# A change to a kernel

A Trainium2 kernel in raw Bass. Each change is traced through the code before it is run; then its result is given, and at the end why.

## The inputs

From the reference program:

~~~python
kernel_name = 'mk_dlrm_tower_d1_rec_r8_e80de9'
~~~

The reference program's inputs, by name, type and shape:

~~~text
dense_ctx: float32 [1024, 16]
ids: int32 [1024, 32]
tbl_0: float32 [125000, 64]
tbl_1: float32 [125000, 64]
tbl_2: float32 [1000, 64]
tbl_3: float32 [1000, 64]
tbl_4: float32 [1250, 64]
tbl_5: float32 [125000, 64]
tbl_6: float32 [12500, 64]
tbl_7: float32 [1250, 64]
tbl_8: float32 [1250, 64]
tbl_9: float32 [1000, 64]
tbl_10: float32 [12500, 64]
tbl_11: float32 [1250, 64]
tbl_12: float32 [1250, 64]
tbl_13: float32 [1000, 64]
tbl_14: float32 [1000, 64]
tbl_15: float32 [1000, 64]
tbl_16: float32 [1250, 64]
tbl_17: float32 [12500, 64]
tbl_18: float32 [1000, 64]
tbl_19: float32 [1250, 64]
tbl_20: float32 [12500, 64]
tbl_21: float32 [1000, 64]
tbl_22: float32 [12500, 64]
tbl_23: float32 [1000, 64]
tbl_24: float32 [1250, 64]
tbl_25: float32 [1000, 64]
tbl_26: float32 [1000, 64]
tbl_27: float32 [12500, 64]
tbl_28: float32 [1000, 64]
tbl_29: float32 [1250, 64]
tbl_30: float32 [1000, 64]
tbl_31: float32 [1000, 64]
W_top1: float32 [544, 512]
b_top1: float32 [512]
W_top2: float32 [512, 256]
b_top2: float32 [256]
W_top3: float32 [256, 1]
L0_rec_kernels: float32 [496, 64, 64]
~~~

## The kernel

This version passes the check below.

~~~python
import concourse.bass as bass
from concourse import mybir
from contextlib import ExitStack
PART = 128
B = 1024
F = 32
D = 64
NF = F // 2
DENSE = 16
H1, H2 = 512, 256
HB = 512
HALVES = B // HB
BT = HB // PART
GROUP = 4
ROWS = 32
PER_Z = GROUP * (ROWS // 2)
DENSE_ROW = 8
def tile_order():
    order = []
    for i in range(F - 2, -1, -1):
        ms = list(range((i + 1) // 2, NF))
        order += [(i, m) for m in (ms if i % 2 else ms[::-1])]
    return order
TILES = tile_order()
UNITS = len(TILES) // 2
for _u in range(UNITS):
    if TILES[2 * _u][1] > TILES[2 * _u + 1][1]:
        TILES[2 * _u], TILES[2 * _u + 1] = TILES[2 * _u + 1], TILES[2 * _u]
Z_TILES = len(TILES) // PER_Z + 1
K_COLS = len(TILES) * PART
K_CHUNK = 1024
K_CHUNKS = K_COLS // K_CHUNK
TILES_A_CHUNK = K_CHUNK // PART
def z_row(t):
    g = t // GROUP
    return t // PER_Z, ROWS * (t % GROUP) + 2 * (g % (ROWS // 2))
def build(nc, ids, tables, kmat, dense_t, w1, b1, w2, b2, w3, out):
    fp32, fp32r, i32 = mybir.dt.float32, mybir.dt.float32r, mybir.dt.int32
    ALU, ACT = mybir.AluOpType, mybir.ActivationFunctionType
    T_SLOTS = 3
    P_SLOTS = 4
    X_SLOTS = 4
    XA_SLOTS = 4
    K_SLOTS = 2
    PAIR_ROWS = 2 * D
    N1, N2 = H1 // PART, H2 // PART
    z_dram = nc.dram_tensor("z_scratch", (Z_TILES, PART, B), fp32, kind="Internal").ap()
    with ExitStack() as ctx:
        def sb(name, shape, dt=fp32):
            return ctx.enter_context(nc.sbuf_tensor(name, shape, dt))
        def sem(name):
            return ctx.enter_context(nc.semaphore(name))
        k_split = sb("k_split", [PART, K_COLS], fp32r)
        x2 = sb("x2", [PART, NF, HB])
        k_raw = sb("k_raw", [PART, K_SLOTS, K_CHUNK])
        prod = sb("prod", [PART, P_SLOTS, 2 * HB])
        x_high = sb("x_high", [PART, XA_SLOTS, HB], fp32r)
        x_low = sb("x_low", [PART, XA_SLOTS, HB], fp32r)
        x_nat = sb("x_nat", [PART, X_SLOTS, BT, PAIR_ROWS])
        z_out = sb("z_out", [PART, HB])
        ids_all = sb("ids_all", [PART, HALVES * BT * F], i32)
        ids_now = sb("ids_now", [PART, BT * F], i32)
        ident = sb("ident", [PART, PART])
        SEL0 = ROWS - 2
        select = sb("select", [PART, SEL0 + ROWS])
        b1_sb = sb("b1_sb", [PART, N1])
        b2_sb = sb("b2_sb", [PART, N2])
        w3_sb = sb("w3_sb", [PART, N2])
        t_ps = ctx.enter_context(nc.psum_tensor("t_ps", [PART, T_SLOTS, 2 * HB], fp32))
        z_ps = ctx.enter_context(nc.psum_tensor("z_ps", [PART, HB], fp32))
        xt_ps = ctx.enter_context(nc.psum_tensor("xt_ps", [PART, HB], fp32))
        w1_sb = x_nat[:, :, :, :].rearrange("p s b c -> p (s b c)").rearrange("p (k n) -> p k n", n=H1)
        w1_last_sb = k_raw[:, 0, 0:H1]
        w2_sb = k_raw[:, 1, 0:N1 * H2]
        h1_sb = prod[:, :, :].rearrange("p s (t b) -> p (s t) b", b=HB)
        h2_sb = x2[:, 0:HALVES * N2, :]
        y_sb = x2[0:1, HALVES * N2:HALVES * N2 + HALVES, :]
        def parts(at, n):
            return k_split[:, at:at + n], k_split[:, at + n:at + 2 * n]
        at_z = 2 * Z_TILES * H1
        at_w2 = at_z + 2 * HALVES * Z_TILES * HB
        at_h1 = at_w2 + 2 * N1 * H2
        w1_parts = [parts(2 * k * H1, H1) for k in range(Z_TILES)]
        z_parts = [[parts(at_z + 2 * (hb * Z_TILES + k) * HB, HB) for k in range(Z_TILES)] for hb in range(HALVES)]
        w2_parts = parts(at_w2, N1 * H2)
        h1_parts = [parts(at_h1 + 2 * q * HB, HB) for q in range(HALVES * N1)]
        MLP_COLS = at_h1 + 2 * HALVES * N1 * HB
        s_small = sem("small_loaded")
        s_kraw = [sem(f"k_raw_loaded{n}") for n in range(K_SLOTS)]
        s_khigh = sem("k_high_ready")
        s_klow = sem("k_low_ready")
        s_const = sem("constants_ready")
        s_ids = sem("ids_now_ready")
        s_pairs = sem("pool_went_on")
        s_gather = [sem(f"gathered{n}") for n in range(X_SLOTS)]
        s_xt = sem("x_transposed")
        s_x2 = sem("x2_ready")
        s_xhigh = sem("x_high_ready")
        s_xlow = sem("x_low_ready")
        s_xsplit = sem("x_split_ready")
        s_t = sem("t_ready")
        s_prod = sem("prod_ready")
        s_sum = sem("sums_done")
        s_xsum = sem("x_sums_done")
        s_zout = sem("z_out_ready")
        s_zstore = sem("z_stored")
        s_weights = sem("weights_loaded")
        s_zload = [sem(f"z_loaded{hb}") for hb in range(HALVES)]
        s_high = sem("mlp_operands_high")
        s_low = sem("mlp_operands_low")
        s_h1high = sem("h1_high")
        s_h1low = sem("h1_low")
        s_layer = sem("layer_outputs_in_psum")
        s_act = sem("layer_outputs_in_sbuf")
        s_out = sem("out_stored")
        def count(h, per_half, n):
            return h * per_half + (per_half + n)
        GATHERED = 16 * 2 * BT
        ZSTORE_CREDIT = 16
        SUMS = len(TILES) // GROUP
        SUMS_A_Z = PER_Z // GROUP
        SPLITS = F - 1
        LAST_Z = Z_TILES - 1
        units_until = {i: max(n for n, (j, _) in enumerate(TILES) if j == i) // 2 + 1 for i in range(F - 1)}
        first_unit = {i: min(n for n, (j, _) in enumerate(TILES) if j == i) // 2 for i in range(F - 1)}
        plan = []
        prepared, summed = F, 0
        def prepare_feature():
            nonlocal prepared
            plan.append(("K", F - prepared))
            prepared -= 1
            if prepared % 2:
                plan.append(("pair", prepared // 2))
            if prepared < F - 1:
                plan.append(("split", prepared))
        for u in range(UNITS):
            i_now = min(TILES[2 * u][0], TILES[2 * u + 1][0])
            while prepared > i_now:
                prepare_feature()
            plan.append(("unit", u))
            while prepared > max(0, i_now - (XA_SLOTS - 1)):
                prepare_feature()
            if u % 2 == 1 and u >= 3:
                plan.append(("sum", summed))
                summed += 1
            if u == first_unit[0]:
                plan.append(("embedding sums", 0))
        while summed < SUMS:
            plan.append(("sum", summed))
            summed += 1
        z_order = []
        for what, n in plan:
            if what == "sum" and n % SUMS_A_Z == SUMS_A_Z - 1:
                z_order.append(n // SUMS_A_Z)
            elif what == "embedding sums":
                z_order.append(LAST_Z)
        Z_KEPT = z_order[-1]
        z_loads = [(0, zt) for zt in z_order] + [(1, zt) for zt in z_order[:-1]]
        z_slot = {key: NF - 1 - n for n, key in enumerate(z_loads)}
        def own_rows(i):
            return (slice(0, D), slice(D, PART)) if i % 2 == 0 else (slice(D, PART), slice(0, D))
        def x2_free(m):
            return max(u for u in range(UNITS) if m in (TILES[2 * u][1], TILES[2 * u + 1][1])) + 1
        def z_raw(hb, zt):
            return x2[:, z_slot[hb, zt], :] if (hb, zt) in z_slot else z_out[:, :]
        SPLIT = [x for zt in z_order for x in (("w1", 0, zt), ("z", 0, zt))]
        SPLIT += [("w2", 0, 0)] + [("z", 1, zt) for zt in z_order]
        def split_operands(kind, hb, k):
            if kind == "w1":
                return (w1_sb[:, k, :] if k < LAST_Z else w1_last_sb), w1_parts[k]
            if kind == "w2":
                return w2_sb, w2_parts
            return z_raw(hb, k), z_parts[hb][k]
        LAYERS = [(1, hb, n) for hb in range(HALVES) for n in range(N1)]
        LAYERS += [(2, hb, n) for hb in range(HALVES) for n in range(N2)]
        LAYERS += [(3, hb, 0) for hb in range(HALVES)]
        BANKS = 2 * T_SLOTS + 2
        def bank(q):
            q = q % BANKS
            return t_ps[:, q // 2, q % 2 * HB:q % 2 * HB + HB] if q < 2 * T_SLOTS else (z_ps, xt_ps)[q % 2][:, :]
        block = ctx.enter_context(nc.Block())
        @block.sync
        def _(sp):
            sp.dma_start(ids_all[:, :], ids).then_inc(s_small, 16)
            sp.dma_start(b1_sb[:, :], b1).then_inc(s_small, 16)
            sp.dma_start(b2_sb[:, :], b2).then_inc(s_small, 16)
            sp.dma_start(w3_sb[:, :], w3).then_inc(s_zstore, 16)
            def load_k(chunk, slot):
                for half in range(2):
                    sp.dma_start(k_raw[D * half:D * half + D, slot, :], chunk).then_inc(s_kraw[slot], 16)
            for slot in range(K_SLOTS):
                load_k(kmat[slot], slot)
            rounds, left = K_CHUNKS // K_SLOTS, K_CHUNKS % K_SLOTS
            with sp.Fori(1, rounds) as r:
                for slot in range(K_SLOTS):
                    sp.wait_ge(s_klow, r * K_SLOTS + (slot + 1 - K_SLOTS))
                    load_k(kmat[bass.ds(r * K_SLOTS + slot, 1)].rearrange("c p n -> (c p) n"), slot)
            for slot in range(left):
                sp.wait_ge(s_klow, (rounds - 1) * K_SLOTS + slot + 1)
                load_k(kmat[rounds * K_SLOTS + slot], slot)
            sp.wait_ge(s_klow, K_CHUNKS)
            sp.dma_start(w1_last_sb, w1[:, LAST_Z]).then_inc(s_weights, 16)
            sp.dma_start(w2_sb, w2).then_inc(s_weights, 16)
            sp.wait_ge(s_xt, count(HALVES, NF, 0))
            sp.dma_start(w1_sb[:, 0:LAST_Z], w1[:, 0:LAST_Z]).then_inc(s_weights, 16)
            sp.wait_ge(s_act, len(LAYERS))
            sp.dma_start(out, y_sb).then_inc(s_out, 16)
            sp.wait_ge(s_out, 16)
        @block.gpsimd
        def _(pool):
            nc.gpsimd.memset(ident[:, :], 0.0).then_inc(s_const, 1)
            nc.gpsimd.memset(select[:, :], 0.0).then_inc(s_const, 1)
            pool.wait_ge(s_small, 48)
            nc.gpsimd.tensor_copy(ids_now[:, :], ids_all[:, 0:BT * F]).then_inc(s_ids, 1)
            pool.wait_ge(s_const, 2)
            nc.gpsimd.affine_select(out=ident[:, :], in_=ident[:, :], compare_op=ALU.not_equal, fill=1.0,
                                    base=0, pattern=[[-1, PART]], channel_multiplier=1).then_inc(s_const, 1)
            pool.wait_ge(s_const, 3)
            nc.gpsimd.memset(select[0:D, SEL0:SEL0 + 1], 1.0).then_inc(s_const, 1)
            pool.wait_ge(s_const, 4)
            nc.gpsimd.memset(select[D:PART, SEL0 + 1:SEL0 + 2], 1.0).then_inc(s_const, 1)
            pool.sem_inc(s_xt, NF)
            pool.sem_inc(s_x2, NF)
            pool.sem_inc(s_t, UNITS)
            pool.sem_inc(s_prod, UNITS)
            pool.sem_inc(s_sum, SUMS)
            pool.sem_inc(s_xsum, 1)
            pool.sem_inc(s_zout, Z_TILES)
            with pool.Fori(0, HALVES) as h:
                pool.wait_ge(s_ids, h + 1)
                pool.sem_inc(s_pairs, 1)
                for n in range(NF):
                    m, slot = NF - 1 - n, n % X_SLOTS
                    pool.wait_ge(s_xt, count(h, NF, n + 1 - X_SLOTS))
                    pool.sem_inc(s_pairs, 1)
                    for r in (1, 0):
                        f = 2 * m + r
                        for bt in range(BT):
                            nc.gpsimd.indirect_dma_start(
                                x_nat[:, slot, bt, D * r:D * r + D], None, tables[f],
                                bass.IndirectOffsetOnAxis(ap=ids_now[:, bt * F + f:bt * F + f + 1], axis=0),
                            ).then_inc(s_gather[slot], 16)
                for slot in range(X_SLOTS):
                    pool.wait_ge(s_gather[slot], (h + 1) * (GATHERED * NF // X_SLOTS))
                    pool.sem_inc(s_pairs, 1)
                nc.gpsimd.tensor_copy(ids_now[:, :], ids_all[:, bass.ds((HALVES - 1 - h) * (BT * F), BT * F)])\
                    .then_inc(s_ids, 1)
            pool.wait_ge(s_xsum, count(HALVES, 1, 0))
            for hb, zt in z_loads:
                m = z_slot[hb, zt]
                pool.wait_ge(s_prod, count(HALVES - 1, UNITS, x2_free(m)))
                pool.wait_ge(s_zstore, 16 * (hb * Z_TILES + z_order.index(zt) + 1) + ZSTORE_CREDIT)
                src = z_dram[zt][:, hb * HB:hb * HB + HB]
                if zt < LAST_Z:
                    pool.dma_start(x2[:, m, :], src).then_inc(s_zload[hb], 16)
                else:
                    lo, hi = DENSE_ROW, DENSE_ROW + DENSE
                    pool.dma_start(x2[0:lo, m, :], src[0:lo, :]).then_inc(s_zload[hb], 16)
                    pool.dma_start(x2[lo:hi, m, :], dense_t[:, hb * HB:hb * HB + HB]).then_inc(s_zload[hb], 16)
                    pool.dma_start(x2[hi:PART, m, :], src[hi:PART, :]).then_inc(s_zload[hb], 16)
        @block.scalar
        def _(act):
            with act.Fori(0, HALVES) as h:
                def pair(m):
                    act.wait_ge(s_xt, count(h, NF, NF - m))
                    act.wait_ge(s_prod, count(h, UNITS, x2_free(m) - UNITS))
                    if m == NF - 1:
                        act.wait_ge(s_xsum, count(h, 1, 0))
                    nc.scalar.copy(x2[:, m, :], xt_ps[:, :]).then_inc(s_x2, 1)
                def high_part(i):
                    own, other = own_rows(i)
                    act.wait_ge(s_x2, count(h, NF, NF - i // 2))
                    before = i + XA_SLOTS
                    if before < F - 1:
                        act.wait_ge(s_t, count(h, UNITS, units_until[before]))
                    else:
                        act.wait_ge(s_t, count(h, UNITS, units_until[i % XA_SLOTS] - UNITS))
                    nc.scalar.copy(x_high[own, i % XA_SLOTS, :], x2[own, i // 2, :]).then_inc(s_xhigh, 1)
                    nc.scalar.copy(x_high[other, i % XA_SLOTS, :], x2[own, i // 2, :])
                def low_part_across(i):
                    own, other = own_rows(i)
                    act.wait_ge(s_xlow, h * SPLITS + (F - 1 - i))
                    nc.scalar.copy(x_low[other, i % XA_SLOTS, :], x_low[own, i % XA_SLOTS, :]).then_inc(s_xsplit, 1)
                def k_chunk(c):
                    with act.If(h < 1):
                        act.wait_ge(s_kraw[c % K_SLOTS], 32 * (c // K_SLOTS + 1))
                        nc.scalar.copy(k_split[:, c * K_CHUNK:(c + 1) * K_CHUNK], k_raw[:, c % K_SLOTS, :])\
                            .then_inc(s_khigh, 1)
                def z_tile(n, src):
                    act.wait_ge(s_zstore, h * (16 * Z_TILES) + (16 * n + ZSTORE_CREDIT))
                    nc.scalar.copy(z_out[:, :], src[:, :]).then_inc(s_zout, 1)
                    act.wait_ge(s_zout, count(h, Z_TILES, n + 1))
                    act.dma_start(z_dram[z_order[n]][:, bass.ds(h * HB, HB)], z_out[:, :]).then_inc(s_zstore, 16)
                n = 0
                waiting = []
                for what, k in plan:
                    if waiting and (what in ("split", "sum") or what == "unit" and k >= first_unit[waiting[0]]):
                        low_part_across(waiting.pop(0))
                    if what == "K":
                        k_chunk(k)
                    elif what == "pair":
                        pair(k)
                    elif what == "split":
                        high_part(k)
                        waiting.append(k)
                    elif what == "sum" and k % SUMS_A_Z == SUMS_A_Z - 1:
                        act.wait_ge(s_sum, count(h, SUMS, k + 1))
                        z_tile(n, z_ps)
                        n += 1
                    elif what == "embedding sums":
                        act.wait_ge(s_xsum, count(h, 1, 1))
                        z_tile(n, xt_ps)
                        n += 1
            act.wait_ge(s_weights, 48)
            act.wait_ge(s_t, count(HALVES, UNITS, 0))
            for kind, hb, k in SPLIT:
                if kind == "z" and k == z_order[0]:
                    act.wait_ge(s_zload[hb], 16 * (sum(b == hb for b, _ in z_loads) + 2))
                raw, (high, _) = split_operands(kind, hb, k)
                if kind == "z" and (hb, k) not in z_slot:
                    act.wait_ge(s_zout, count(HALVES, Z_TILES, 0))
                nc.scalar.copy(high, raw).then_inc(s_high, 1)
            for q in range(HALVES * N1):
                act.wait_ge(s_act, q + 1)
                nc.scalar.copy(h1_parts[q][0], h1_sb[:, q, :]).then_inc(s_h1high, 1)
            act.wait_ge(s_zstore, 16 * HALVES * Z_TILES + ZSTORE_CREDIT)
        @block.vector
        def _(dve):
            with dve.Fori(0, HALVES) as h:
                waiting = []
                def low_part():
                    i = waiting.pop(0)
                    own, _ = own_rows(i)
                    dve.wait_ge(s_xhigh, h * SPLITS + (F - 1 - i))
                    nc.vector.tensor_tensor(x_low[own, i % XA_SLOTS, :], x2[own, i // 2, :],
                                            x_high[own, i % XA_SLOTS, :].bitcast(fp32), ALU.subtract).then_inc(s_xlow, 1)
                def k_chunk(c):
                    with dve.If(h < 1):
                        dve.wait_ge(s_khigh, c + 1)
                        low = k_split[D:PART, c * K_CHUNK:(c + 1) * K_CHUNK]
                        nc.vector.tensor_tensor(low, k_raw[D:PART, c % K_SLOTS, :], low.bitcast(fp32), ALU.subtract)\
                            .then_inc(s_klow, 1)
                for what, k in plan:
                    if what in ("K", "split", "sum") and waiting:
                        low_part()
                    if what == "K":
                        k_chunk(k)
                    if what == "split":
                        waiting.append(k)
                    if what != "unit":
                        continue
                    (ia, ma), (ib, mb) = TILES[2 * k], TILES[2 * k + 1]
                    if waiting and waiting[0] >= min(ia, ib):
                        low_part()
                    dve.wait_ge(s_t, count(h, UNITS, k + 1))
                    if k == first_unit[min(ia, ib)]:
                        dve.wait_ge(s_x2, count(h, NF, NF - min(ia, ib) // 2))
                    if k % 2 == 0:
                        dve.wait_ge(s_sum, count(h, SUMS, k // 2 + 1 - P_SLOTS // 2))
                    if ma == mb:
                        xj = x2[:, ma:ma + 1, :].broadcast_to([PART, 2, HB])
                    else:
                        xj = x2[:, ma:mb + 1, :]
                    view = lambda t: t.rearrange("p (t b) -> p t b", b=HB)
                    nc.vector.tensor_tensor(view(prod[:, k % P_SLOTS, :]), view(t_ps[:, k % T_SLOTS, :]), xj,
                                            ALU.mult).then_inc(s_prod, 1)
                    if waiting:
                        low_part()
            for n, item in enumerate(SPLIT):
                raw, (high, low) = split_operands(*item)
                dve.wait_ge(s_high, n + 1)
                nc.vector.tensor_tensor(low, raw, high.bitcast(fp32), ALU.subtract).then_inc(s_low, 1)
            def h1_low_part(q):
                high, low = h1_parts[q]
                dve.wait_ge(s_h1high, q + 1)
                nc.vector.tensor_tensor(low, h1_sb[:, q, :], high.bitcast(fp32), ALU.subtract).then_inc(s_h1low, 1)
            dve.wait_ge(s_small, 48)
            dve.wait_ge(s_sum, count(HALVES, SUMS, 0))
            dve.wait_ge(s_prod, count(HALVES, UNITS, 0))
            for q, (layer, hb, n) in enumerate(LAYERS):
                dve.wait_ge(s_layer, q + 1)
                if layer == 3:
                    nc.vector.tensor_copy(y_sb[0:1, hb, :], bank(q)[0:1, :]).then_inc(s_act, 1)
                else:
                    bias, dst = (b1_sb, h1_sb[:, q, :]) if layer == 1 else (b2_sb, h2_sb[:, hb * N2 + n, :])
                    nc.vector.tensor_scalar(dst, bank(q), bias[:, n:n + 1], 0.0, ALU.add, ALU.max).then_inc(s_act, 1)
                if 1 <= q <= HALVES * N1:
                    h1_low_part(q - 1)
        @block.tensor
        def _(pe):
            pe.wait_ge(s_const, 5)
            with pe.Fori(0, HALVES) as h:
                def pair(m):
                    n, slot = NF - 1 - m, (NF - 1 - m) % X_SLOTS
                    pe.wait_ge(s_gather[slot], h * (GATHERED * NF // X_SLOTS) + GATHERED * (n // X_SLOTS + 1))
                    if n == 0:
                        pe.wait_ge(s_zout, count(h, Z_TILES, z_order.index(LAST_Z) + 1 - Z_TILES))
                    pe.wait_ge(s_x2, count(h, NF, n))
                    for bt in range(BT):
                        last = nc.tensor.transpose(xt_ps[:, bt * PART:bt * PART + PART], x_nat[:, slot, bt, :], ident[:, :])
                    last.then_inc(s_xt, 1)
                def unit(u):
                    pe.wait_ge(s_prod, count(h, UNITS, max(u + 1 - T_SLOTS, 0)))
                    for t in (2 * u, 2 * u + 1):
                        i, m = TILES[t]
                        if u == first_unit[i]:
                            pe.wait_ge(s_xsplit, h * SPLITS + (F - 1 - i))
                        if t % TILES_A_CHUNK == 0:
                            pe.wait_ge(s_klow, t // TILES_A_CHUNK + 1)
                        dst = t_ps[:, u % T_SLOTS, t % 2 * HB:t % 2 * HB + HB]
                        weights = k_split[:, t * PART:t * PART + PART]
                        nc.tensor.matmul(dst, weights, x_high[:, i % XA_SLOTS, :], start=True, stop=False)
                        last = nc.tensor.matmul(dst, weights, x_low[:, i % XA_SLOTS, :], start=False, stop=True)
                    last.then_inc(s_t, 1)
                def selector(k):
                    return select[:, SEL0 - 2 * k:SEL0 - 2 * k + ROWS]
                def sum_round(g):
                    pe.wait_ge(s_prod, count(h, UNITS, 2 * g + 2))
                    k = g % SUMS_A_Z
                    if g == 0:
                        pe.wait_ge(s_zout, count(h, Z_TILES, 0))
                    elif k == 0:
                        pe.wait_ge(s_zout, count(h, Z_TILES, z_order.index(g // SUMS_A_Z - 1) + 1))
                    for c in range(GROUP):
                        u = 2 * g + c // 2
                        last = nc.tensor.matmul(z_ps[ROWS * c:ROWS * c + ROWS, :], selector(k),
                                                prod[:, u % P_SLOTS, c % 2 * HB:c % 2 * HB + HB],
                                                start=(k == 0), stop=(k == SUMS_A_Z - 1))
                    last.then_inc(s_sum, 1)
                def embedding_sums():
                    pe.wait_ge(s_x2, count(h, NF, NF))
                    for m in range(NF):
                        k, c = m // GROUP, m % GROUP
                        last = nc.tensor.matmul(xt_ps[ROWS * c:ROWS * c + ROWS, :], selector(k), x2[:, m, :],
                                                start=(k == 0), stop=(k == NF // GROUP - 1))
                    last.then_inc(s_xsum, 1)
                steps = {"pair": pair, "unit": unit, "sum": sum_round, "embedding sums": lambda _: embedding_sums()}
                for what, k in plan:
                    if what in steps:
                        steps[what](k)
            def product(dst, w, x, cols, first, last_one):
                (wh, wl), (xh, xl) = w, x
                nc.tensor.matmul(dst, wh[:, cols], xh, start=first, stop=False)
                nc.tensor.matmul(dst, wl[:, cols], xh, start=False, stop=False)
                return nc.tensor.matmul(dst, wh[:, cols], xl, start=False, stop=last_one)
            pe.wait_ge(s_prod, count(HALVES, UNITS, 0))
            pe.wait_ge(s_zout, count(HALVES, Z_TILES, 0))
            for hb in range(HALVES):
                for k in z_order:
                    pe.wait_ge(s_low, SPLIT.index(("z", hb, k)) + 1)
                    for n in range(N1):
                        last = product(bank(hb * N1 + n), w1_parts[k], z_parts[hb][k],
                                       slice(n * PART, n * PART + PART), k == z_order[0], k == z_order[-1])
                        if k == z_order[-1]:
                            last.then_inc(s_layer, 1)
            for hb in range(HALVES):
                for n in range(N2):
                    q = LAYERS.index((2, hb, n))
                    pe.wait_ge(s_act, q - BANKS + 1)
                    for k in range(N1):
                        pe.wait_ge(s_h1low, hb * N1 + k + 1)
                        last = product(bank(q), w2_parts, h1_parts[hb * N1 + k],
                                       slice(k * H2 + n * PART, k * H2 + n * PART + PART), k == 0, k == N1 - 1)
                    last.then_inc(s_layer, 1)
            for hb in range(HALVES):
                q = LAYERS.index((3, hb, 0))
                pe.wait_ge(s_act, LAYERS.index((2, hb, N2 - 1)) + 1)
                for k in range(N2):
                    last = nc.tensor.matmul(bank(q)[0:1, :], w3_sb[:, k:k + 1], h2_sb[:, hb * N2 + k, :],
                                            start=(k == 0), stop=(k == N2 - 1))
                last.then_inc(s_layer, 1)
def kernel(**inputs):
    import numpy as np
    import concourse.bacc as bacc
    from concourse.bass_utils import run_bass_kernel_spmd
    given = {k: np.asarray(v) for k, v in inputs.items()}
    pair = {}
    for i in range(F):
        for j in range(i + 1, F):
            pair[i, j] = len(pair)
    kernels = given["L0_rec_kernels"]
    kmat = np.zeros((len(TILES), D, 2, D), kernels.dtype)
    w_top1 = given["W_top1"]
    w1 = np.zeros((Z_TILES, PART, H1), w_top1.dtype)
    for t, (i, m) in enumerate(TILES):
        zt, row = z_row(t)
        for r in range(2):
            if 2 * m + r > i:
                p = pair[i, 2 * m + r]
                kmat[t, :, r] = kernels[p]
                w1[zt, row + r] = w_top1[F + p]
    for f in range(F):
        m = f // 2
        w1[-1, ROWS * (m % GROUP) + 2 * (m // GROUP) + f % 2] = w_top1[f]
    w1[-1, DENSE_ROW:DENSE_ROW + DENSE] = w_top1[F + len(pair):]
    kmat = kmat.reshape(K_CHUNKS, TILES_A_CHUNK, D, PART).transpose(0, 2, 1, 3).reshape(K_CHUNKS, D, K_CHUNK)
    arrays = {
        "ids": given["ids"].reshape(HALVES * BT, PART, F).transpose(1, 0, 2).reshape(PART, -1),
        "kmat": kmat,
        "dense_t": given["dense_ctx"].T,
        "w1": w1.transpose(1, 0, 2),
        "b1": given["b_top1"].reshape(-1, PART).T,
        "w2": given["W_top2"].reshape(-1, PART, H2).transpose(1, 0, 2).reshape(PART, -1),
        "b2": given["b_top2"].reshape(-1, PART).T,
        "w3": given["W_top3"].reshape(-1, PART).T,
        **{f"tbl_{f}": given[f"tbl_{f}"] for f in range(F)},
    }
    arrays = {f"in_{k}": np.ascontiguousarray(v) for k, v in arrays.items()}
    nc = bacc.Bacc("TRN2", target_bir_lowering=False, num_devices=1, dynamic_dma_scratch_size=4096)
    aps = {k[3:]: nc.dram_tensor(k, a.shape, mybir.dt.from_np(a.dtype), kind="ExternalInput").ap()
           for k, a in arrays.items()}
    out = nc.dram_tensor("out_y", (1, B), mybir.dt.float32, kind="ExternalOutput").ap()
    tables = [aps.pop(f"tbl_{f}") for f in range(F)]
    build(nc, tables=tables, out=out, **aps)
    result = run_bass_kernel_spmd(nc, [arrays], core_ids=[0])
    return result.results[0]["out_y"].reshape(B, 1)
~~~

## The check

Each version is built for the chip and then run in the instruction-level simulator with its race detector on. The run must end, and the outputs must be finite and agree with the reference within bounds. A version can fail by a data race, a semaphore race, a deadlock, NaN or inf, wrong values, a read of memory that it has not written, or a refusal by the build. The simulator fills memory that was never written with NaN and refuses most reads of bytes that still belong to an earlier tile.

## Change 1, to the kernel above

~~~diff
--- before.py
+++ after.py
@@ -43,6 +43,7 @@
     XA_SLOTS = 4
     K_SLOTS = 2
     PAIR_ROWS = 2 * D
+    POOL_CHUNKS = 14
     N1, N2 = H1 // PART, H2 // PART
     z_dram = nc.dram_tensor("z_scratch", (Z_TILES, PART, B), fp32, kind="Internal").ap()
     with ExitStack() as ctx:
@@ -226,6 +227,12 @@
             pool.sem_inc(s_sum, SUMS)
             pool.sem_inc(s_xsum, 1)
             pool.sem_inc(s_zout, Z_TILES)
+            def k_low_part(c):
+                pool.wait_ge(s_khigh, c + 1)
+                pool.wait_ge(s_klow, c)
+                low = k_split[D:PART, c * K_CHUNK:(c + 1) * K_CHUNK]
+                nc.gpsimd.tensor_tensor(low, k_raw[D:PART, c % K_SLOTS, :], low.bitcast(fp32), ALU.subtract)\
+                    .then_inc(s_klow, 1)
             with pool.Fori(0, HALVES) as h:
                 pool.wait_ge(s_ids, h + 1)
                 pool.sem_inc(s_pairs, 1)
@@ -240,6 +247,12 @@
                                 x_nat[:, slot, bt, D * r:D * r + D], None, tables[f],
                                 bass.IndirectOffsetOnAxis(ap=ids_now[:, bt * F + f:bt * F + f + 1], axis=0),
                             ).then_inc(s_gather[slot], 16)
+                    due = range(2 * (n + 1 - X_SLOTS), 2 * (n + 2 - X_SLOTS) if n < NF - 1 else K_CHUNKS)
+                    due = [c for c in due if c >= POOL_CHUNKS]
+                    if due:
+                        with pool.If(h < 1):
+                            for c in due:
+                                k_low_part(c)
                 for slot in range(X_SLOTS):
                     pool.wait_ge(s_gather[slot], (h + 1) * (GATHERED * NF // X_SLOTS))
                     pool.sem_inc(s_pairs, 1)
@@ -343,7 +356,7 @@
                 for what, k in plan:
                     if what in ("K", "split", "sum") and waiting:
                         low_part()
-                    if what == "K":
+                    if what == "K" and k < POOL_CHUNKS:
                         k_chunk(k)
                     if what == "split":
                         waiting.append(k)
~~~

### Trace

1. The diff, hunk by hunk.
- Hunk 1 adds `POOL_CHUNKS = 14`.
- Hunk 2 adds `k_low_part(c)` on GpSimd: waits on `s_khigh` and `s_klow`, reads `k_raw[D:PART, c % 2]` and `k_split[D:PART, chunk c]`, writes the same `k_split` bytes as fp32r, increments `s_klow`.
- Hunk 3 calls it after the gathers of trip `n`, under `pool.If(h < 1)`, for chunks 14 and up.
- Hunk 4 limits VectorE's `k_chunk(k)` to `k < 14`, which removes `dve.wait_ge(s_khigh, c + 1)` and the increment for c = 14..31.

2. Constants. For i from 30 to 0 the tile count is `16 - (i+1)//2`: 1,1,2,2,...,15,15,16, in sum 256. So UNITS = 128, K_CHUNKS = 32, and chunk c is first used by tile 8c, unit 4c. `prepare_feature` runs 32 times and appends `("K", F - prepared)`, so K c goes with feature 31−c, followed by `pair (31−c)//2` when c is even. Pair index n = 15−m follows K 2n. No buffer is added.

3. The `due` lists. `range(2(n−3), 2(n−2))` gives chunks 2n−6 and 2n−5. For n ≤ 9 the largest is 13, so the list is empty. n=10 gives 14, 15; n=11 gives 16, 17; n=14 gives 22, 23. n=15 gives `range(24, 32)`. Every chunk 14..31 is handled once, in rising order, and only for h = 0. The total on `s_klow` is 14 + 18 = 32, which matches `sp.wait_ge(s_klow, K_CHUNKS)`.

4. Can `s_klow` be met by different increments now that two engines raise it? Waiters are SP (values 1..30 and 32), PE (`t // TILES_A_CHUNK + 1`) and GpSimd. GpSimd's first increment follows `pool.wait_ge(s_klow, 14)`, which only VectorE's fourteen increments can fill. Each later one follows `wait_ge(s_klow, c)`, so increment c+1 is issued after increment c has landed. Value v therefore always means chunks 0..v−1 are done, as before. The same wait separates consecutive GpSimd instructions. The Trainium skill, "GPSIMD Engine Reference", warns that these are no barrier between Q7 cores, and here a completion wait stands between them.

5. Reads of the new instruction, c = 14. `k_split[D:PART, 14336:15360]` is written by ScalarE's copy with `.then_inc(s_khigh, 1)`; GpSimd waits `s_khigh >= 15`. ScalarE is the only incrementer and its copies run in chunk order. `k_raw` slot 0 is written by `load_k`; ScalarE waited `s_kraw[0] >= 32 * 8` before that copy, so the load is ordered ahead through `s_khigh`. For c = 31: slot 1, `s_khigh >= 32`, columns 31744..32768, the end of `K_COLS` = 32768.

6. Overwrites and later readers. SP loads chunk c after `s_klow >= c − 1` (r=8, slot 0: 16 + 1 − 2 = 15 for chunk 16), which is GpSimd's increment for chunk 14, the last reader of that slot. `w1_last_sb` and `w2_sb` alias `k_raw` and load after `s_klow >= 32`. PE reads chunk c after `s_klow >= c + 1`. The MLP writes into `k_split` follow `act.wait_ge(s_t, count(HALVES, UNITS, 0))`, which comes after PE's reads and so after every GpSimd write.

7. Is there a wait cycle? GpSimd trip n waits `s_xt >= 16 + n − 3`, that is pair index n−4 transposed. Take n=10. It then waits for ScalarE's K14 and K15. In ScalarE's order K14 precedes pair index 7, and K15 follows it. Pair 7 needs PE's transpose of gather 7, issued earlier. ScalarE's K15 needs chunk 15 loaded, which needs `s_klow >= 14` from VectorE. K14 is planned when prepared = 18, after the unit with `i_now` = 20. Features 30..21 hold 1+1+2+2+3+3+4+4+5+5 = 30 tiles, so that is unit 15; K15 follows unit 18. PE units up to 18 need chunks 0..4 only.

8. Does the delay of gather 11 block K15? Gather 11 feeds pair index 11, planned after K22, far behind K15 on both ScalarE and PE. In general GpSimd at trip n needs ScalarE up to K(2n−5), which needs pairs up to index n−3, and those gathers are issued. The load of chunk 2n−5 needs low part 2n−7, done in trip n−1. The load of chunk 2n−6 needs low part 2n−8, also done. Every dependency points backwards.

9. Does ScalarE, blocked at a K step, hold back a transpose GpSimd needs? Trip 11 waits for pair index 7 transposed, which precedes K15 and is already past. ScalarE at K16 waits for low part 14, done in trip 10. Trip 12 waits for pair index 8, which follows K16 and needs `s_x2` from pair 7's copy and gather 8, both available.

10. Does PE need a chunk before GpSimd can make it? Chunk 14 is first read at unit 56, tile 112. Cumulative tiles reach 110 after feature 11, so this lies in feature 10, with prepared = 7 and ScalarE's plan past K24. Chunk 14 depends only on steps near unit 15. For the last trip, chunks 24..31: K24 is planned after unit 55 (feature 10 begins at tile 110), and chunk 24 is read at unit 96. K31 is planned when `i_now` = 3, tile 196, unit 98. By then PE needs chunk 24 only, and chunk 24 needs K24. K26 needs low part 24, K31 needs low part 29, which needs K29. All 16 gathers of h = 0 are issued before these waits. Chunk 31 is read at unit 124, after K31.

11. The end of the trip. The gather waits and the `ids_now` copy now come after chunk 31. Gathers of h = 1 start later, and PE needs them only after unit 127 of h = 0. `ids_now` is still guarded by the `s_gather` waits.

12. Waits lost on VectorE. `s_khigh >= c + 1` guarded only the removed subtraction. `low_part` keeps `s_xhigh`, the product keeps `s_t`, `s_x2`, `s_sum`, and the `what in ("K", ...)` call to `low_part()` stays.

13. Operand legality. All three operands are SBUF, so the PSUM bar on GpSimd does not apply. Both inputs start at partition 64 and span 64 partitions, the output likewise. Elements are 4 bytes and aligned. The output dtype is fp32r, written by a GpSimd `tensor_tensor`. Whether GpSimd may write fp32r, and how it rounds, the Trainium skill does not say. The value stored is raw minus high, a small residue, so a rounding difference would be second order. The shared port with VectorE's two-input instructions only blocks, per the Trainium skill, "SBUF — State Buffer".

14. Weighing. Semaphore counts, orderings and the wait graph all close. The riskiest new access is GpSimd's in-place write of `k_split[D:PART]`, closed by `pool.wait_ge(s_khigh, c + 1)` before it and `pe.wait_ge(s_klow, t // TILES_A_CHUNK + 1)` after it. The open point is a possible build refusal of the fp32r output on GpSimd, which no printed line decides. The version is expected to pass.

Verdict before the run: it passes the check (chance of passing: 77 in 100).

### Result

The version failed with a data race.

~~~text
RaceCondition: Serialization hazard (Pool instruction with Q7 core 4 reading SBUF partitions 64-79 then Pool instruction with Q7 core 0 reading SBUF partitions 64-79): the earlier instruction completes at semaphore $108 >= 384 and engine Pool has only waited for $108 >= 256 when the current instruction issues; two Q7 cores both reading, or both writing, the same 16 SBUF partitions at the same time can corrupt data and hang the Pool engine (seen on trn2 hardware). Make the Pool engine wait for the earlier instruction's completion before it issues the current one.
Earlier instruction:
I-378 :  PL DMACopy out=[dt.float32@x_nat_set+384:[[2048, 128], [1, 64]]] in=[dt.float32@in_tbl_14_set:[[64, 1000], [1, 64]], dt.int32@ids_now_set+110:[[128, 128], [1, 1]], R[Pool_last_index_376]] queue=qPoolDynamic mode=Copy oob_is_err=True cce_op=AluOpType.bypass single_packet=False ant_dge_precooked=False  update:S[gathered0]+=16
Current instruction:
I-439 :  PL TensorTensor wait:S[k_low_ready]>=14 out=[dt.float32r@k_split_set+2111488:[[32768, 64], [1, 1024]]] in=[dt.float32@k_raw_set+131072:[[2048, 64], [1, 1024]], dt.float32@k_split_set+2111488:[[32768, 64], [1, 1024]]] op=AluOpType.subtract  update:S[k_low_ready]++1
~~~

## Trying a fix

The message sets the last gather of trip n = 8 (`in_tbl_14`, slot 0) against `k_low_part(14)` in trip 10. Each trip adds `GATHERED` = 128, so that gather completes at 384. Trip 10's `s_xt` wait covers pair indices 0..6, hence only gathers 0 and 4 of slot 0: 256. The gather's ids operand starts at partition 0, so core 4 reads 64-79. The new subtraction starts at `D` = 64, so core 0 reads those partitions. Its `[D:PART]` operands are the fault; step 4's wait orders only the subtractions. A repair needs matching cores or completed gathers. Taking rows `0:D` matches them without draining the gathers: `load_k` fills both halves alike, ScalarE puts the high part in both, and the x operands repeat across halves.

~~~diff
--- before.py
+++ after.py
@@ -231,6 +231,6 @@
                 pool.wait_ge(s_khigh, c + 1)
                 pool.wait_ge(s_klow, c)
-                low = k_split[D:PART, c * K_CHUNK:(c + 1) * K_CHUNK]
-                nc.gpsimd.tensor_tensor(low, k_raw[D:PART, c % K_SLOTS, :], low.bitcast(fp32), ALU.subtract)\
+                low = k_split[0:D, c * K_CHUNK:(c + 1) * K_CHUNK]
+                nc.gpsimd.tensor_tensor(low, k_raw[0:D, c % K_SLOTS, :], low.bitcast(fp32), ALU.subtract)\
                     .then_inc(s_klow, 1)
             with pool.Fori(0, HALVES) as h:
~~~

Cores 0-3 now serve partitions 0-63 in both the subtraction and the gathers, so no two cores share a block. For chunks 14..31 the low part lies above the high part, and the matmul sums the same products. Both `s_kraw` loads, `s_khigh` and `s_klow` cover the lower half as they did the upper; no count changes. The remaining risks are a later wait cycle hidden by this stop and GpSimd's fp32r result; both look small. Chance of passing: 86 in 100.

The patched version passed the check.

The run confirms that matching the cores cures the fault, without an added wait and with GpSimd keeping chunks 14 to 31; the patched version was not run on a chip. No overlap is given up. Halves now differ by chunk: VectorE's low parts stay in `D:PART`, GpSimd's lie in `0:D`. That is harmless here, since each matmul sums over all 128 rows and the x operands repeat across the halves. The printed code shows no other place to mend.

## Why change 1 failed

The rule comes from the message: two Q7 cores must not both read, or both write, the same 16 SBUF partitions at once, even in different tensors. Cores count from an operand's start partition. In the passing kernel every GpSimd reader starts at partition 0, so each block is always read by the same core. A chip can be harmed: by the message, such an overlap can corrupt data and hang the Pool engine.

The trace in hindsight. Step 4 went wrong: "The same wait separates consecutive GpSimd instructions." `wait_ge(s_klow, c)` separates one `k_low_part` from the low part before it only. Eight `indirect_dma_start` calls stand directly before the `pool.If(h < 1)` block and, except at n = 15, eight more come after it. No step treated the gathers as neighbours of the subtraction.

Step 13 noted "Both inputs start at partition 64" and tested legality only. Set beside `ids_now[:, ...]`, which starts at partition 0, it shows two different cores on the same partitions.

Step 11 rightly put the `ids_now` copy after chunk 31 in issue order, but it did not test that pair: no `s_klow` wait stands between them. The copy starts at partition 0 as well, so in the patched version it too meets the subtraction on matching cores.

Step 14 was false in saying that the orderings all close. The failing access was the subtraction's read beside a gather in flight, not the in-place write that it called the riskiest. Its open point, the fp32r output on GpSimd, was no obstacle: the patched version keeps that output, was built and passed.

To carry over. When a compute instruction moves to GpSimd, compare its operands' start partitions with those of the GpSimd instructions still in flight on both sides, indirect gathers with their SBUF index reads included. Different cores that both read, or both write, the same 16 partitions need a completion wait even when the tensors differ; where the data allow it, a start partition that gives each block to the same core removes the conflict without one.
